# A change to a kernel

A Trainium2 kernel in raw Bass. Each change is traced through the code before it is run; then its result is given, and at the end why.

## The inputs

From the reference program:

~~~python
kernel_name = 'mk_conv_preact_d2_conv_nchw64_e97c25'
_drawn_inputs = setup_inputs
def setup_inputs(seed: int = 0):
    np.random.seed(seed)
    _w = jnp.asarray
    def _rec_inputs():
        import jax
        import jax.numpy as jnp
        _gk = jax.random.key(seed)
        x = -0.000125 + 0.9999 * jax.random.normal(jax.random.fold_in(_gk, 1), (8, 64, 256, 256), jnp.float32)
        return x
    x = _rec_inputs()
    def _L0_conv_setup():
        import jax, jax.numpy as jnp
        import numpy as np
        MODES1 = 32
        MODES2 = 32
        def _dct1_last(x):
            ext = jnp.concatenate([x, x[..., -2:0:-1]], axis=-1)
            return jnp.fft.rfft(ext, axis=-1).real.astype(x.dtype)
        def _dct1_2d(x):
            x = _dct1_last(x)
            x = jnp.swapaxes(x, -1, -2)
            x = _dct1_last(x)
            return jnp.swapaxes(x, -1, -2)
        key = jax.random.key(seed)
        k1, k2, k3 = jax.random.split(key, 3)
        B, Cin, Cout, H, W = (8, 64, 64, 256, 256)
        scale = 1.0 / (Cin * Cout)
        x = jax.random.normal(k1, (B, Cin, H, W), dtype=jnp.float32)
        weights1 = scale * jax.random.uniform(k2, (Cin, Cout, MODES1, MODES2), dtype=jnp.float32)
        weights2 = scale * jax.random.uniform(k3, (Cin, Cout, MODES1, MODES2), dtype=jnp.float32)
        return {'x': x, 'weights1': weights1, 'weights2': weights2}
    _L0_conv_all = _L0_conv_setup()
    _L0_conv_in = {k: v for k, v in _L0_conv_all.items() if k in ('weights1', 'weights2', )}
    del _L0_conv_all
    def _L1_conv_setup():
        import jax, jax.numpy as jnp
        import numpy as np
        key = jax.random.key(seed)
        k1, k2 = jax.random.split(key)
        B, H, W, D, K = (32, 64, 64, 64, 1024)
        x = jax.random.normal(k1, (B, H, W, D), dtype=jnp.float32)
        embeddings = jax.random.normal(k2, (D, K), dtype=jnp.float32) * 0.1
        return {'x': x, 'embeddings': embeddings}
    _L1_conv_all = _L1_conv_setup()
    _L1_conv_in = {k: v for k, v in _L1_conv_all.items() if k in ('embeddings', )}
    del _L1_conv_all
    return {
        "x": x,
        "L0_conv_weights1": _L0_conv_in["weights1"],
        "L0_conv_weights2": _L0_conv_in["weights2"],
        "L1_conv_embeddings": _L1_conv_in["embeddings"],
    }
def setup_inputs(seed=0):
    import zlib
    import numpy as np
    out = dict(_drawn_inputs(seed))
    spreads = {}
    factors = {'L1_conv_embeddings': 35.263}
    for name, (base, spread) in spreads.items():
        noise = np.random.default_rng([zlib.crc32(name.encode()), seed]).standard_normal(out[name].shape)
        drawn = base * np.exp(spread * noise) if base else spread * noise
        out[name] = jnp.asarray(drawn.astype(out[name].dtype))
    for name, factor in factors.items():
        out[name] = (out[name] * factor).astype(out[name].dtype)
    return out
~~~

## The kernel

This version passes the check below. Parts that the changes do not touch are left out, as marked.

~~~python
from contextlib import ExitStack
import numpy as np
import concourse.bass as bass
from concourse import mybir
ALU = mybir.AluOpType
ACT = mybir.ActivationFunctionType
AX_X = mybir.AxisListType.X
F32 = mybir.dt.float32
F16 = mybir.dt.float16
I32 = mybir.dt.int32
U32 = mybir.dt.uint32
RMAX = bass.bass_isa.ReduceOp.max
P = 128
B, C, H, W = 8, 64, 256, 256
CG = 2
NG = B * C // CG
U = 8
NI = NG // U
T2 = H // P
MX, MY = 64, 32
HALF = MX // 2 * MY
CH = 128
NCH = HALF // CH
KX = CH // MY
CB = 512 // C
NB = MY // CB
WI = 16
WO = C // WI
D = 64
K = 1024
NP = K // 2
NT = CG * H * W // D // P
PT = 7
ROW = 3 * D + 4
DC = float((2 * (H - 1)) * (2 * (W - 1)))
EPS = 1e-5
E_SCALE = 2.0 ** 14
Y_SCALE = 2.0 ** 7
ONE = 2.0 ** 15
class Group:
    def __init__(self, i, r):
        self.i, self.r = i, r
        self.n = U * i + r
        self.buf8, self.buf4, self.buf2 = r % 8, r % 4, r % 2
    def visit(self, size):
        return U // size * self.i + self.r // size
    def exists(self):
        return not isinstance(self.n, int) or 0 <= self.n < NG
def need(eng, sem, count):
    if not isinstance(count, int) or count > 0:
        eng.wait_ge(sem, count)
def program(nc, x, w1, w2, emb, c_fh, c_fw, c_ih, c_iw, c_id, c_gm, c_rm, out):
    spec = nc.dram_tensor("spec", [B, C, MX * MY], F32, kind="Internal").ap()
    mixed = nc.dram_tensor("mixed", [NG, MX, CG * MY], F32, kind="Internal").ap()
    table = nc.dram_tensor("table", [NP, ROW], F32, kind="Internal").ap()
    x_g = x.rearrange("b (g i) (p t) w -> (b g) p i (t w)", i=CG, t=T2)
    out_g = out.rearrange("b (g i) (p t) w -> (b g) p i (t w)", i=CG, t=T2)
    spec_g = spec.rearrange("b (g i) (x y) -> (b g) (i x) y", i=CG, y=MY)
    spec_c = spec.rearrange("b c m -> c b m")
    mixed_b = mixed.rearrange("(b g) x f -> b g x f", b=B)
    w_m = [w.rearrange("i o x y -> i o (x y)") for w in (w1, w2)]
    with ExitStack() as ctx:
        def sb(name, shape, dt=F32):
            return ctx.enter_context(nc.sbuf_tensor(name, shape, dt))
        def sem(name):
            return ctx.enter_context(nc.semaphore(name))
        bank = [ctx.enter_context(nc.psum_tensor(f"bank{n}", [P, 512], F32)) for n in range(8)]
# ... lines 68 to 71 left out
        ident = sb("ident", [P, P])
# ... lines 73 to 78 left out
        avg_all = sb("avg_all", [P, P])
        consts = ((fh, c_fh), (fw, c_fw), (ih, c_ih), (iw, c_iw), (ident, c_id), (gmask, c_gm), (rmask, c_rm))
        E = sb("E", [P, NP, 2])
        S = sb("S", [P, 2, NP])
# ... lines 83 to 89 left out
        sc = sb("sc", [P, 9])
        amax0, amax, inv_a, inv_s, ymul, ymulh, bscale, escale, ymuln = (sc[:, n:n + 1] for n in range(9))
        X = sb("X", [P, 8, CG * T2 * W])
# ... lines 93 to 107 left out
        taken = [0]
        def from_arena(*dims):
            size = int(np.prod(dims))
            taken[0] += size
            assert taken[0] <= 2 * C * CH
            names = "abc"[:len(dims)]
            return arena[:, taken[0] - size:taken[0]].rearrange(
                f"p ({' '.join(names)}) -> p {' '.join(names)}", **dict(zip(names, dims)))
# ... lines 116 to 118 left out
        M = sb("M", [MX, 2, CG * MY])
        Ts = sb("Ts", [CG * MY, T2 * P])
        sums = sb("sums", [P, 3])
        squares = sb("squares", [P, CG * T2 * W], F16)
        small = sb("small", [P, 8])
        mean1, delta2, ve, rs, rr, rrn, nb = (small[:, n:n + 1] for n in range(7))
        YS = sb("YS", [P, NT, 2 * D], F16)
        Y = from_arena(4, NT, D)
        t1 = sb("t1", [P, 2, NT, P], F16)
        t2 = sb("t2", [P, 2, NT, P], F16)
        R = from_arena(4, NP)
        Fm = from_arena(4, NP)
        mx = sb("mx", [P, 4])
        idx = sb("idx", [P, 2, NT, 8], U32)
        q = from_arena(2, NT, ROW)
        prod = from_arena(PT, D)
        prodv = from_arena(NT - PT, D)
        dot = sb("dot", [P, NT])
        odd = sb("odd", [P, NT], I32)
        consts_in = sem("consts_in")
        emb_in = sem("emb_in")
        held = {n: sem(f"held_{n}") for n in ("pe", "act", "dve", "pool")}
        dve_step = sem("dve_step")
# ... lines 142 to 158 left out
        o_out = [sem(f"o_out{n}") for n in range(2)]
        x_in = [sem(f"x_in{n}") for n in range(8)]
        m_in = [sem(f"m_in{n}") for n in range(2)]
        y_out = [sem(f"y_out{n}") for n in range(8)]
        gath = [sem(f"gath{n}") for n in range(4)]
        b_inv, b_t, b_conv, b_x1, b_sq, b_st, b_mean, b_delta2, b_ve, b_rs, b_rr, b_nb = (
            sem("b_" + n) for n in "inv t conv x1 sq st mean delta2 ve rs rr nb".split())
        b_y, b_yl, b_tp, b_te, b_sc, b_rl, b_ttr, b_mi, b_p, b_dot, b_red, b_sel, b_pr, b_fin = (
            sem("b_" + n) for n in "y yl tp te sc rl ttr mi p dot red sel pr fin".split())
        def hold(eng, name, count):
            if not isinstance(count, int):
                eng.sem_inc(held[name], 1)
        block = ctx.enter_context(nc.Block())
        @block.sync
        def _(sp):
            sp.dma_start(E[0:D], emb.rearrange("d (j e) -> d j e", e=2)).then_inc(emb_in, 16)
            sp.dma_start(E[D:P], emb.rearrange("d (j e) -> d j e", e=2)).then_inc(emb_in, 16)
            for tile, src in consts:
                sp.dma_start(tile[:], src).then_inc(consts_in, 16)
            def load_weights(c, v, outs=slice(0, C)):
                for n in range(2):
                    sp.dma_start(Wc[64 * n:64 * n + 64, v, outs],
                                 w_m[n][:, outs, bass.ds(c * CH, CH)]).then_inc(w_in[v], 16)
            def group_a(g):
                need(sp, a_h, g.n - 7)
                need(sp, a_bn, g.n - 7)
                sp.dma_start(X[:, g.buf8].rearrange("p (i f) -> p i f", i=CG), x_g[g.n]).then_inc(xa_in[g.buf8], 16)
            def store_a(g):
                need(sp, a_f, g.n + 1)
                sp.dma_start(spec_g[g.n], Fs[:, g.buf8]).then_inc(fs_out[g.buf8], 16)
            def body_a(i):
                for r in range(U):
                    group_a(Group(i, r))
                    if Group(i, r - 6).exists():
                        store_a(Group(i, r - 6))
            body_a(0)
# ... lines 195 to 206 left out
            def load_m(i, v):
                c = 2 * i + v
                need(sp, m_x, c - 1)
                for n in range(2):
                    sp.dma_start(Xc[64 * n:64 * n + 64, v],
                                 spec_c[:, :, bass.ds(c * CH + n * HALF, CH)]).then_inc(xs_in[v], 16)
                if not (isinstance(i, int) and i == 0):
                    need(sp, m_mm, NB * (c - 1))
                    load_weights(c, v)
# ... lines 216 to 220 left out
            def load_x(g):
                need(sp, y_out[g.buf8], 16 * g.visit(8))
                sp.dma_start(X[:, g.buf8].rearrange("p (i f) -> p i f", i=CG), x_g[g.n]).then_inc(x_in[g.buf8], 16)
            def load_modes(g):
                need(sp, b_inv, g.n - 1)
                sp.dma_start(M[:, g.buf2], mixed[g.n]).then_inc(m_in[g.buf2], 16)
            def store_y(g):
                need(sp, b_fin, g.n + 1)
                sp.dma_start(out_g[g.n], X[:, g.buf8].rearrange("p (i f) -> p i f", i=CG)).then_inc(y_out[g.buf8], 16)
            sp.wait_ge(a_h, NG)
            sp.wait_ge(a_bn, NG)
# ... lines 232 to 237 left out
            def body(i):
                for r in range(U):
                    if Group(i, r + 3).exists():
                        load_modes(Group(i, r + 3))
                    if Group(i, r - 1).exists():
                        store_y(Group(i, r - 1))
                    if Group(i, r + 5).exists():
                        load_x(Group(i, r + 5))
# ... lines 246 to 253 left out
        def _(pe):
# ... lines 255 to 266 left out
            def dct_h(g):
                need(pe, xa_in[g.buf8], 16 * (g.visit(8) + 1))
                need(pe, a_u, g.n - 1)
                xg = X[:, g.buf8].rearrange("p (i t w) -> p t i w", i=CG, t=T2)
                for t in range(T2):
                    last = nc.tensor.matmul(bank[g.buf2][0:MX], fh[:, t], xg[:, t], start=t == 0, stop=t == T2 - 1)
                last.then_inc(a_h, 1)
            def turn(g):
                need(pe, a_u, g.n + 1)
                need(pe, a_ut, g.n - 1)
                hold(pe, "pe", g.n)
                for wc in range(2):
                    for i in range(CG):
                        last = nc.tensor.transpose(bank[2 + g.buf2][:, (2 * wc + i) * MX:(2 * wc + i + 1) * MX],
                                                   Us[:, g.buf2, i * W + wc * P:i * W + (wc + 1) * P],
                                                   ident[0:MX, 0:MX])
                last.then_inc(a_tr, 1)
            def dct_w(g):
                need(pe, a_ut, g.n + 1)
                need(pe, a_f, g.n - 1)
                for wc in range(2):
                    last = nc.tensor.matmul(bank[4 + g.buf2][:, 0:MY], UTs[:, g.buf2, wc * P:(wc + 1) * P],
                                            fw[:, wc], start=wc == 0, stop=wc == 1)
                last.then_inc(a_w, 1)
            def body_a(i):
                for r in range(U):
                    dct_h(Group(i, r))
                    if Group(i, r - 2).exists():
                        dct_w(Group(i, r - 2))
                    if Group(i, r - 1).exists():
                        turn(Group(i, r - 1))
# ... lines 298 to 303 left out
            pe.wait_ge(a_mvc, NI)
            nc.tensor.matmul(bank[6][:, 0:NG], avg[:], mv_all[:, :, 0], start=True, stop=True).then_inc(s_mean, 1)
            pe.wait_ge(s_dev, 1)
            nc.tensor.matmul(bank[7][:, 0:NG], avg[:], dev_all[:], start=True, stop=True).then_inc(s_var, 1)
            pe.wait_ge(a_ut, NG)
            pe.wait_ge(a_f, NG)
            def mix(i, v):
# ... lines 311 to 313 left out
                for bk in range(NB):
                    need(pe, m_ev, NB * (c - 2) + bk + 1)
                    hold(pe, "pe", i)
                    for j in range(KX):
                        for n in range(CB):
                            m = j * MY + bk * CB + n
                            last = nc.tensor.matmul(bank[NB * v + bk][32 * j:32 * j + 2 * B, n * C:(n + 1) * C],
                                                    Xb[:, v, m], Wc[:, v, :, m], start=True, stop=True,
                                                    tile_position=(0, 32 * j))
                    last.then_inc(m_mm, 1)
# ... lines 324 to 326 left out
                for v in range(2):
                    mix(i, v)
            pe.wait_ge(m_ev, NB * NCH)
            tp = bank[7][:].bitcast(F16).rearrange("p (k f) -> p k f", k=NT // 2)
            def inverse_h(g):
                need(pe, m_in[g.buf2], 16 * (g.visit(2) + 1))
                need(pe, b_ve, g.n)
                hold(pe, "pe", g.n)
                nc.tensor.matmul(bank[6][0:CG * MY, 0:T2 * P], M[:, g.buf2], ih[:], start=True,
                                 stop=True).then_inc(b_inv, 1)
            def inverse_w(g, i):
                need(pe, x_in[g.buf8], 16 * (g.visit(8) + 1))
                need(pe, b_t, g.n + 1)
                need(pe, b_x1, 2 * g.n + i)
                nc.tensor.matmul(bank[6][:], ident[:], X[:, g.buf8, 512 * i:512 * (i + 1)], start=True, stop=False)
                rows = slice(i * MY, (i + 1) * MY)
                for t in range(T2):
                    last = nc.tensor.matmul(bank[6][:, t * W:(t + 1) * W], Ts[rows, t * P:(t + 1) * P],
                                            iw[rows], start=False, stop=t == T2 - 1)
                last.then_inc(b_conv, 1)
            def statistics(g):
                need(pe, b_sq, g.n + 1)
                nc.tensor.matmul(bank[6][:, 0:3], avg_all[:], sums[:], start=True, stop=True).then_inc(b_st, 1)
            def turn_y(g, half):
                need(pe, b_yl, g.n + 1)
                need(pe, b_te, 2 * g.n + half)
                for k in range(NT // 2):
                    last = nc.tensor.transpose(tp[:, k], YS[:, half * (NT // 2) + k], ident16[:])
                last.then_inc(b_tp, 1)
            def scores(g, k):
                n = NT * g.n + k
                if k % (NT // 2) == 0:
                    need(pe, b_te, 2 * g.n + 1 + k // (NT // 2))
                need(pe, b_ttr, n - 3)
                need(pe, b_rl, n - 1)
                for rows, tile, codes in ((P, t1, eh), (D + 3, t2, el)):
                    for e in range(2):
                        last = nc.tensor.matmul(bank[4 + k % 2 if e else k % 4][:], tile[0:rows, g.buf2, k],
                                                codes[0:rows, e], start=rows == P, stop=rows != P)
                last.then_inc(b_sc, 1)
            def body_b(i):
                for r in range(U):
                    g, one, two = Group(i, r), Group(i, r + 1), Group(i, r + 2)
                    for k in range(NT):
                        scores(g, k)
                        if two.exists():
                            if k == 0:
                                inverse_h(two)
                            if k == 3:
                                inverse_w(two, 0)
                            if k == 5:
                                inverse_w(two, 1)
                            if k == 9:
                                statistics(two)
                        if one.exists():
                            if k == 12:
                                turn_y(one, 0)
                            if k == 15:
                                turn_y(one, 1)
            for r in range(2):
                inverse_h(Group(0, r))
                inverse_w(Group(0, r), 0)
                inverse_w(Group(0, r), 1)
                statistics(Group(0, r))
            turn_y(Group(0, 0), 0)
            turn_y(Group(0, 0), 1)
            body_b(0)
            with pe.Fori(1, NI - 1) as i:
                body_b(i)
            body_b(NI - 1)
        @block.scalar
        def _(act):
            def take_u(g):
                need(act, a_h, g.n + 1)
                need(act, a_tr, g.n - 1)
                nc.scalar.copy(Us[:, g.buf2], bank[g.buf2][0:MX]).then_inc(a_u, 1)
            def take_f(g):
                need(act, a_w, g.n + 1)
                need(act, fs_out[g.buf8], 16 * g.visit(8))
                nc.scalar.copy(Fs[:, g.buf8], bank[4 + g.buf2][:, 0:MY]).then_inc(a_f, 1)
            def body_a(i):
                for r in range(U):
                    take_u(Group(i, r))
                    if Group(i, r - 2).exists():
                        take_f(Group(i, r - 2))
            body_a(0)
# ... lines 413 to 416 left out
            def take_mix(i, v):
# ... lines 418 to 427 left out
                for n in range(2):
                    for j in range(KX):
                        act.dma_start(mixed_b[:, :, bass.ds(c * KX + j + n * MX // 2, 1)],
                                      Oc[32 * j + n * B:32 * j + (n + 1) * B, v].rearrange(
                                          "b (g i) y -> b g (i y)", i=CG).unsqueeze(2)).then_inc(o_out[v], 16)
            take_mix(0, 0)
            take_mix(0, 1)
# ... lines 435 to 437 left out
            tp = bank[7][:].bitcast(F16).rearrange("p (k f) -> p k f", k=NT // 2)
            def take_t(g):
                need(act, b_inv, g.n + 1)
                need(act, b_conv, 2 * g.n)
                nc.scalar.copy(Ts[:], bank[6][0:CG * MY, 0:T2 * P]).then_inc(b_t, 1)
            def take_x(g, i):
                need(act, b_conv, 2 * g.n + i + 1)
                need(act, b_st, g.n)
                nc.scalar.activation(X[:, g.buf8, 512 * i:512 * (i + 1)], bank[6][:], ACT.Identity,
                                     accum_out=sums[:, i:i + 1]).then_inc(b_x1, 1)
            def square_sum(g):
                need(act, b_x1, 2 * g.n + 2)
                nc.scalar.activation(squares[:], X[:, g.buf8], ACT.Square, scale=-1.0,
                                     bias=mean_all[:, bass.ds(g.n, 1)], accum_out=sums[:, 2:3]).then_inc(b_sq, 1)
            def delta2_of(g):
                need(act, b_mean, g.n + 1)
                need(act, b_ve, g.n)
                hold(act, "act", g.n)
                nc.scalar.activation(delta2, mean1, ACT.Square, scale=-1.0,
                                     bias=mean_all[:, bass.ds(g.n, 1)]).then_inc(b_delta2, 1)
            def scale_of(g):
                need(act, b_rs, g.n + 1)
                need(act, b_y, g.n)
                nc.scalar.activation(rr, rs, ACT.Identity, scale=ymul)
                nc.scalar.activation(rrn, rs, ACT.Identity, scale=ymuln).then_inc(b_rr, 1)
            def bias_of(g):
                need(act, b_rr, g.n + 1)
                nc.scalar.activation(nb, mean1, ACT.Identity, scale=rrn).then_inc(b_nb, 1)
            def high_half(g):
                need(act, b_nb, g.n + 1)
                need(act, b_tp, 2 * g.n)
                xg = X[:, g.buf8].rearrange("p (k d) -> p k d", d=D)
                nc.scalar.activation(YS[:, :, 0:D], xg, ACT.Identity, bias=nb, scale=rr)
            def normalise(g):
                need(act, b_p, g.n - 3)
                need(act, b_dot, g.n - 3)
                xg = X[:, g.buf8].rearrange("p (k d) -> p k d", d=D)
                nc.scalar.activation(Y[:, g.buf4], xg, ACT.Identity, bias=nb, scale=rr).then_inc(b_y, 1)
            def take_y(g, half):
                need(act, b_tp, 2 * g.n + half + 1)
                need(act, b_sc, NT * (g.n - 1))
                ks = slice(half * (NT // 2), (half + 1) * (NT // 2))
                nc.scalar.copy(t1[:, g.buf2, ks], tp)
                nc.scalar.copy(t2[0:D, g.buf2, ks], tp[0:D]).then_inc(b_te, 1)
            def relu(g, k):
                n = NT * g.n + k
                need(act, b_sc, n + 1)
                need(act, b_ttr, n - 3)
                nc.scalar.activation(R[:, k % 4], bank[4 + k % 2][:], ACT.Relu).then_inc(b_rl, 1)
            def body_b(i):
                for r in range(U):
                    g, one, two = Group(i, r), Group(i, r + 1), Group(i, r + 2)
                    for k in range(NT):
                        relu(g, k)
                        if one.exists():
                            if k == 3:
                                scale_of(one)
                            if k == 4:
                                bias_of(one)
                            if k == 7:
                                high_half(one)
                            if k == 8:
                                normalise(one)
                            if k == 13:
                                take_y(one, 0)
                            if k == 15:
                                take_y(one, 1)
                        if two.exists():
                            if k == 1:
                                take_t(two)
                            if k == 3:
                                take_x(two, 0)
                            if k == 5:
                                take_x(two, 1)
                            if k == 6:
                                square_sum(two)
                            if k == 13:
                                delta2_of(two)
            act.wait_ge(codes_ready, 1)
            for r in range(2):
                take_t(Group(0, r))
                take_x(Group(0, r), 0)
                take_x(Group(0, r), 1)
                square_sum(Group(0, r))
                delta2_of(Group(0, r))
                if r == 0:
                    scale_of(Group(0, 0))
                    bias_of(Group(0, 0))
                    high_half(Group(0, 0))
                    normalise(Group(0, 0))
            take_y(Group(0, 0), 0)
            take_y(Group(0, 0), 1)
            body_b(0)
            with act.Fori(1, NI - 1) as i:
                body_b(i)
            body_b(NI - 1)
        @block.vector
        def _(dve):
            steps = [0]
            def then(ins):
                steps[0] += 1
                ins.then_inc(dve_step, 1)
                dve.wait_ge(dve_step, steps[0])
            V = nc.vector
            V.memset(avg[:], 1.0 / P)
            V.memset(avg_all[:], 1.0 / (P * CG * T2 * W))
            V.memset(ones[:], 1.0)
            V.memset(mhalf[:], -0.5)
# ... lines 546 to 548 left out
            dve.wait_ge(consts_in, 16 * len(consts))
            V.tensor_copy(ident16[:], ident[:]).then_inc(ids_ready, 1)
            dve.wait_ge(emb_in, 32)
            Ef = E[:].rearrange("p j e -> p (j e)")
            V.tensor_reduce(amax0, Ef, AX_X, ALU.max, apply_absolute_value=True).then_inc(amax_in, 1)
            V.tensor_tensor(S2[:].rearrange("p e j -> p j e"), E[:], E[:], ALU.mult).then_inc(esq_in, 1)
            dve.wait_ge(amax_all, 1)
            then(V.tensor_scalar(amax, amax, 1e-30, None, ALU.max))
# ... lines 557 to 593 left out
            def stats(g):
                need(dve, xa_in[g.buf8], 16 * (g.visit(8) + 1))
                for n in range(2):
                    last = V.bn_stats(st[:, g.buf8, n], X[:, g.buf8, 512 * n:512 * (n + 1)])
                last.then_inc(a_bn, 1)
            def join(g):
                need(dve, a_bn, g.n + 1)
                need(dve, a_mvc, g.visit(8))
                hold(dve, "dve", g.n)
                V.bn_aggr(mvs[:, g.buf8], st[:, g.buf8]).then_inc(a_mv, 1)
            def take_ut(g):
                need(dve, a_tr, g.n + 1)
                need(dve, a_w, g.n - 1)
                V.tensor_copy(UTs[:, g.buf2], bank[2 + g.buf2][:, 0:256]).then_inc(a_ut, 1)
            def body_a(i):
                for r in range(U):
                    stats(Group(i, r))
                    if Group(i, r - 1).exists():
                        take_ut(Group(i, r - 1))
                    join(Group(i, r))
                need(dve, a_mv, U * (i + 1))
                V.tensor_copy(mv_all[:, bass.ds(U * i, U), :], mvs[:]).then_inc(a_mvc, 1)
# ... lines 616 to 622 left out
            then(V.tensor_tensor(dev_all[:], dev_all[:], dev_all[:], ALU.mult))
            V.tensor_tensor(dev_all[:], dev_all[:], mv_all[:, :, 1], ALU.add).then_inc(s_dev, 1)
            gm = gmask[:].unsqueeze(1).broadcast_to([P, B, C // CG])
            then(V.tensor_tensor(sel8[:], mean_all[:].rearrange("p (b g) -> p b g", b=B), gm, ALU.mult))
            then(V.tensor_reduce(m_c[:], sel8[:], AX_X, ALU.add))
            dve.wait_ge(s_var, 1)
            then(V.tensor_tensor(sel8[:], bank[7][:, 0:NG].rearrange("p (b g) -> p b g", b=B), gm, ALU.mult))
            then(V.tensor_reduce(v_c[:], sel8[:], AX_X, ALU.add))
            V.tensor_scalar(v_c[:], v_c[:], EPS, None, ALU.add).then_inc(s_ve, 1)
            dve.wait_ge(s_rstd, 1)
            then(V.scalar_tensor_tensor(dc_fix[:], m_c[0:C], DC, r_c[0:C], ALU.mult, ALU.mult))
            def scale(i, v):
                c = 2 * i + v
                need(dve, xs_in[v], 32 * (i + 1))
                need(dve, m_mm, NB * (c - 1))
                for n in range(2):
                    half = slice(64 * n, 64 * n + 64)
                    last = V.tensor_tensor(Xb[half, v, :, n * B:(n + 1) * B],
                                           Xc[half, v].rearrange("p b m -> p m b"),
                                           r_c[half].unsqueeze(1).broadcast_to([64, CH, B]), ALU.mult)
                if isinstance(i, int) and c == 0:
                    then(last)
                    last = V.tensor_tensor(Xb[0:C, v, 0, 0:B], Xb[0:C, v, 0, 0:B], dc_fix[:], ALU.subtract)
                last.then_inc(m_x, 1)
            scale(0, 0)
            scale(0, 1)
            with dve.Fori(1, NCH // 2) as i:
                for v in range(2):
                    scale(i, v)
            def mean_of(g):
                need(dve, b_st, g.n + 1)
                need(dve, b_nb, g.n)
                V.tensor_reduce(mean1, bank[6][:, 0:2], AX_X, ALU.add).then_inc(b_mean, 1)
            def variance_of(g):
                need(dve, b_delta2, g.n + 1)
                V.scalar_tensor_tensor(ve, bank[6][:, 2:3], EPS, delta2, ALU.add, ALU.subtract).then_inc(b_ve, 1)
            def best(g, k):
                n = NT * g.n + k
                need(dve, b_rl, n + 1)
                need(dve, b_mi, n - 3)
                need(dve, b_ttr, n)
                hold(dve, "dve", g.n)
                V.tensor_tensor_reduce(out=Fm[:, k % 4], in0=bank[k % 4][:], in1=R[:, k % 4], scale=1.0,
                                       scalar=-3.0e38, op0=ALU.add, op1=ALU.max,
                                       accum_out=mx[:, k % 4:k % 4 + 1]).then_inc(b_ttr, 1)
            def find(g, k):
                if k == 0:
                    two = Group(g.i, g.r - 2)
                    need(dve, gath[two.buf4], 16 * NT * (two.visit(4) + 1))
                    hold(dve, "dve", g.n)
                V.max_index(idx[:, g.buf2, k], mx[:, k % 4:k % 4 + 1].broadcast_to([P, 8]),
                            Fm[:, k % 4]).then_inc(b_mi, 1)
            def dot_of(g, n):
                k = PT + n
                if n == 0:
                    need(dve, gath[g.buf4], 16 * NT * (g.visit(4) + 1))
                    need(dve, b_sel, g.n)
                    hold(dve, "dve", g.n)
                ins = V.tensor_tensor_reduce(out=prodv[:, n], in0=q[:, g.buf2, k, 2 * D:3 * D], in1=Y[:, g.buf4, k],
                                             scale=1.0, scalar=0.0, op0=ALU.mult, op1=ALU.add,
                                             accum_out=dot[:, k:k + 1])
                if k == NT - 1:
                    ins.then_inc(b_dot, 1)
            def sum_products(g):
                need(dve, b_p, g.n + 1)
                V.tensor_reduce(dot[:, 0:PT], prod[:], AX_X, ALU.add).then_inc(b_red, 1)
            def choose(g):
                need(dve, b_red, g.n + 1)
                need(dve, b_dot, g.n + 1)
                V.tensor_tensor(odd[:], dot[:], q[:, g.buf2, :, 3 * D], ALU.is_gt).then_inc(b_sel, 1)
            def settle(g):
                need(dve, b_sel, g.n + 1)
                hold(dve, "dve", g.n)
                V.copy_predicated(q[:, g.buf2, :, 0:D], odd[:].unsqueeze(2).broadcast_to([P, NT, D]),
                                  q[:, g.buf2, :, D:2 * D]).then_inc(b_pr, 1)
            def small_step(g, k, at):
                before, two = Group(g.i, g.r - 1), Group(g.i, g.r + 2)
                slot = 2 * k + at
                if before.exists():
                    if 10 <= slot < 10 + NT - PT:
                        dot_of(before, slot - 10)
                    if slot == 10 + NT - PT:
                        sum_products(before)
                    if slot == 11 + NT - PT:
                        choose(before)
                    if slot == 12 + NT - PT:
                        settle(before)
                if two.exists():
                    if slot == 16:
                        mean_of(two)
                    if slot == 24:
                        variance_of(two)
            def body_b(i):
                for r in range(U):
                    g, before = Group(i, r), Group(i, r - 1)
                    for k in range(NT):
                        best(g, k)
                        small_step(g, k, 0)
                        if k > 0:
                            find(g, k - 1)
                        elif before.exists():
                            find(before, NT - 1)
                        small_step(g, k, 1)
            for r in range(2):
# ... lines 727 to 729 left out
            with dve.Fori(1, NI - 1) as i:
                body_b(i)
            body_b(NI - 1)
            last = Group(NI - 1, U - 1)
            dve.wait_ge(b_ttr, NT * NG)
            find(last, NT - 1)
            for n in range(NT - PT):
                dot_of(last, n)
            sum_products(last)
            choose(last)
            settle(last)
        @block.gpsimd
        def _(pool):
            G = nc.gpsimd
# ... lines 744 to 747 left out
            def inverse_deviation(g):
                need(pool, b_ve, g.n + 1)
                need(pool, b_rr, g.n)
                G.tensor_tensor(rs, ve, mhalf[:, 0:1], ALU.pow).then_inc(b_rs, 1)
            def low_half(g):
                need(pool, b_y, g.n + 1)
                G.tensor_tensor(YS[:, :, D:2 * D], Y[:, g.buf4], YS[:, :, 0:D], ALU.subtract).then_inc(b_yl, 1)
            def gather(g, k):
                need(pool, b_mi, NT * g.n + k + 1)
                if k == 0:
                    need(pool, b_fin, g.n - 1)
                hold(pool, "pool", g.n)
                G.indirect_dma_start(out=q[:, g.buf2, k], out_offset=None, in_=table,
                                     in_offset=bass.IndirectOffsetOnAxis(ap=idx[:, g.buf2, k, 0:1], axis=0)
                                     ).then_inc(gath[g.buf4], 16)
            def products(g):
                need(pool, gath[g.buf4], 16 * NT * (g.visit(4) + 1))
                need(pool, b_red, g.n)
                G.tensor_tensor(prod[:], q[:, g.buf2, 0:PT, 2 * D:3 * D], Y[:, g.buf4, 0:PT], ALU.mult).then_inc(b_p, 1)
            def finish(g):
                need(pool, b_pr, g.n + 1)
                xg = X[:, g.buf8].rearrange("p (k d) -> p k d", d=D)
                G.tensor_tensor(xg, xg, q[:, g.buf2, :, 0:D], ALU.add).then_inc(b_fin, 1)
            def body_b(i):
                for r in range(U):
                    g, before = Group(i, r), Group(i, r - 1)
                    one, two = Group(i, r + 1), Group(i, r + 2)
                    for k in range(NT):
                        gather(g, k)
                        if before.exists():
                            if k == 3:
                                products(before)
                            if k == 10:
                                finish(before)
                        if one.exists() and k == 6:
                            low_half(one)
                        if two.exists() and k == 13:
                            inverse_deviation(two)
            pool.wait_ge(tab_out, 16)
            inverse_deviation(Group(0, 0))
            low_half(Group(0, 0))
            inverse_deviation(Group(0, 1))
            body_b(0)
# ... lines 791 to 795 left out
def shape_constants():
    def cosines(freq, pos, n, weight_of):
        ends = (weight_of == 0) | (weight_of == n - 1)
        return np.cos(np.pi * np.multiply.outer(pos, freq) / (n - 1)) * np.where(ends, 1.0, 2.0)
# ... lines 800 to 805 left out
    iw = np.tile(cosines(ky, w, W, ky[None, :]).T, (CG, 1))
    gm = (np.arange(P)[:, None] % C) // CG == np.arange(C // CG)[None, :]
    rm = np.arange(P)[:, None] == D + np.arange(3)[None, :]
    return [np.ascontiguousarray(a, dtype=np.float32) for a in (fh, fw, ih, iw, np.eye(P), gm, rm)]
def kernel(x, L0_conv_weights1, L0_conv_weights2, L1_conv_embeddings):
    import concourse.bacc as bacc
    from concourse.bass_utils import run_bass_kernel_spmd
    nc = bacc.Bacc("TRN2", target_bir_lowering=False, num_devices=1)
    given = [x, L0_conv_weights1, L0_conv_weights2, L1_conv_embeddings] + shape_constants()
    names = ["x", "w1", "w2", "emb", "c_fh", "c_fw", "c_ih", "c_iw", "c_id", "c_gm", "c_rm"]
    arrays = {n: np.ascontiguousarray(a) for n, a in zip(names, given)}
    args = [nc.dram_tensor(n, a.shape, F32, kind="ExternalInput").ap() for n, a in arrays.items()]
    args.append(nc.dram_tensor("y", (B, C, H, W), F32, kind="ExternalOutput").ap())
    program(nc, *args)
    return run_bass_kernel_spmd(nc, [arrays], core_ids=[0]).results[0]["y"]
~~~

## The check

Each version is built for the chip and then run in the instruction-level simulator with its race detector on. The run must end, and the outputs must be finite and agree with the reference within bounds. A version can fail by a data race, a semaphore race, a deadlock, NaN or inf, wrong values, a read of memory that it has not written, or a refusal by the build. The simulator fills memory that was never written with NaN and refuses most reads of bytes that still belong to an earlier tile. The race detector takes semaphore waits and drains, with what follows from them, as order. Queue order serves between TensorE's matmuls and transposes, except in the row-tile case below; on another engine it does not order a compute instruction's write after an earlier compute instruction's read, whatever the distance. It also counts as data races, when nothing orders them, two engines on one PSUM bank and 32-partition quadrant, reads included; two matmuls from different row tiles of one tiling mode into one bank and quadrant; and two Pool instructions in which different Q7 cores both read or both write the same 16 partitions, the cores being counted from each operand's start partition. A wait on an engine's compute instruction covers its earlier compute instructions. Most reads of SBUF or PSUM bytes last written under another tensor's name are refused, padding included.

## Change 1, to the kernel above

~~~diff
--- before.py
+++ after.py
@@ -30,8 +30,8 @@
 K = 1024
 NP = K // 2
 NT = CG * H * W // D // P
-PT = 7
 ROW = 3 * D + 4
+SUMS = 508
 DC = float((2 * (H - 1)) * (2 * (W - 1)))
 EPS = 1e-5
 E_SCALE = 2.0 ** 14
@@ -131,8 +131,7 @@
         mx = sb("mx", [P, 4])
         idx = sb("idx", [P, 2, NT, 8], U32)
         q = from_arena(2, NT, ROW)
-        prod = from_arena(PT, D)
-        prodv = from_arena(NT - PT, D)
+        prod = from_arena(NT, D)
         dot = sb("dot", [P, NT])
         odd = sb("odd", [P, NT], I32)
         consts_in = sem("consts_in")
@@ -163,8 +162,8 @@
         gath = [sem(f"gath{n}") for n in range(4)]
         b_inv, b_t, b_conv, b_x1, b_sq, b_st, b_mean, b_delta2, b_ve, b_rs, b_rr, b_nb = (
             sem("b_" + n) for n in "inv t conv x1 sq st mean delta2 ve rs rr nb".split())
-        b_y, b_yl, b_tp, b_te, b_sc, b_rl, b_ttr, b_mi, b_p, b_dot, b_red, b_sel, b_pr, b_fin = (
-            sem("b_" + n) for n in "y yl tp te sc rl ttr mi p dot red sel pr fin".split())
+        b_y, b_yl, b_tp, b_te, b_sc, b_rl, b_ttr, b_mi, b_p, b_red, b_sel, b_pr, b_fin = (
+            sem("b_" + n) for n in "y yl tp te sc rl ttr mi p red sel pr fin".split())
         def hold(eng, name, count):
             if not isinstance(count, int):
                 eng.sem_inc(held[name], 1)
@@ -330,15 +329,19 @@
             tp = bank[7][:].bitcast(F16).rearrange("p (k f) -> p k f", k=NT // 2)
             def inverse_h(g):
                 need(pe, m_in[g.buf2], 16 * (g.visit(2) + 1))
-                need(pe, b_ve, g.n)
+                need(pe, b_x1, 2 * g.n)
                 hold(pe, "pe", g.n)
                 nc.tensor.matmul(bank[6][0:CG * MY, 0:T2 * P], M[:, g.buf2], ih[:], start=True,
                                  stop=True).then_inc(b_inv, 1)
+            def add_x(g, i):
+                if i == 0:
+                    need(pe, b_ve, g.n)
+                    need(pe, x_in[g.buf8], 16 * (g.visit(8) + 1))
+                    need(pe, b_t, g.n + 1)
+                else:
+                    need(pe, b_x1, 2 * g.n + 1)
+                nc.tensor.matmul(bank[6][:], ident[:], X[:, g.buf8, 512 * i:512 * (i + 1)], start=True, stop=False)
             def inverse_w(g, i):
-                need(pe, x_in[g.buf8], 16 * (g.visit(8) + 1))
-                need(pe, b_t, g.n + 1)
-                need(pe, b_x1, 2 * g.n + i)
-                nc.tensor.matmul(bank[6][:], ident[:], X[:, g.buf8, 512 * i:512 * (i + 1)], start=True, stop=False)
                 rows = slice(i * MY, (i + 1) * MY)
                 for t in range(T2):
                     last = nc.tensor.matmul(bank[6][:, t * W:(t + 1) * W], Ts[rows, t * P:(t + 1) * P],
@@ -346,7 +349,7 @@
                 last.then_inc(b_conv, 1)
             def statistics(g):
                 need(pe, b_sq, g.n + 1)
-                nc.tensor.matmul(bank[6][:, 0:3], avg_all[:], sums[:], start=True, stop=True).then_inc(b_st, 1)
+                nc.tensor.matmul(bank[6][:, SUMS:SUMS + 3], avg_all[:], sums[:], start=True, stop=True).then_inc(b_st, 1)
             def turn_y(g, half):
                 need(pe, b_yl, g.n + 1)
                 need(pe, b_te, 2 * g.n + half)
@@ -366,28 +369,34 @@
                 last.then_inc(b_sc, 1)
             def body_b(i):
                 for r in range(U):
-                    g, one, two = Group(i, r), Group(i, r + 1), Group(i, r + 2)
+                    g, one, two, three = (Group(i, r + n) for n in range(4))
                     for k in range(NT):
                         scores(g, k)
                         if two.exists():
                             if k == 0:
-                                inverse_h(two)
-                            if k == 3:
+                                add_x(two, 0)
+                            if k == 1:
                                 inverse_w(two, 0)
+                            if k == 4:
+                                add_x(two, 1)
                             if k == 5:
                                 inverse_w(two, 1)
                             if k == 9:
                                 statistics(two)
                         if one.exists():
-                            if k == 12:
+                            if k == 10:
                                 turn_y(one, 0)
-                            if k == 15:
+                            if k == 13:
                                 turn_y(one, 1)
+                        if three.exists() and k == 12:
+                            inverse_h(three)
             for r in range(2):
                 inverse_h(Group(0, r))
-                inverse_w(Group(0, r), 0)
-                inverse_w(Group(0, r), 1)
+                for n in range(CG):
+                    add_x(Group(0, r), n)
+                    inverse_w(Group(0, r), n)
                 statistics(Group(0, r))
+            inverse_h(Group(0, 2))
             turn_y(Group(0, 0), 0)
             turn_y(Group(0, 0), 1)
             body_b(0)
@@ -470,7 +479,6 @@
                 nc.scalar.activation(YS[:, :, 0:D], xg, ACT.Identity, bias=nb, scale=rr)
             def normalise(g):
                 need(act, b_p, g.n - 3)
-                need(act, b_dot, g.n - 3)
                 xg = X[:, g.buf8].rearrange("p (k d) -> p k d", d=D)
                 nc.scalar.activation(Y[:, g.buf4], xg, ACT.Identity, bias=nb, scale=rr).then_inc(b_y, 1)
             def take_y(g, half):
@@ -478,6 +486,8 @@
                 need(act, b_sc, NT * (g.n - 1))
                 ks = slice(half * (NT // 2), (half + 1) * (NT // 2))
                 nc.scalar.copy(t1[:, g.buf2, ks], tp)
+            def take_yh(g, half):
+                ks = slice(half * (NT // 2), (half + 1) * (NT // 2))
                 nc.scalar.copy(t2[0:D, g.buf2, ks], tp[0:D]).then_inc(b_te, 1)
             def relu(g, k):
                 n = NT * g.n + k
@@ -486,33 +496,37 @@
                 nc.scalar.activation(R[:, k % 4], bank[4 + k % 2][:], ACT.Relu).then_inc(b_rl, 1)
             def body_b(i):
                 for r in range(U):
-                    g, one, two = Group(i, r), Group(i, r + 1), Group(i, r + 2)
+                    g, one, two, three = (Group(i, r + n) for n in range(4))
                     for k in range(NT):
                         relu(g, k)
                         if one.exists():
+                            if k == 1:
+                                scale_of(one)
+                            if k == 2:
+                                bias_of(one)
                             if k == 3:
-                                scale_of(one)
-                            if k == 4:
-                                bias_of(one)
+                                high_half(one)
+                            if k == 5:
+                                normalise(one)
+                            if k == 11:
+                                take_y(one, 0)
+                            if k == 12:
+                                take_yh(one, 0)
+                            if k == 14:
+                                take_y(one, 1)
+                            if k == 15:
+                                take_yh(one, 1)
+                        if two.exists():
+                            if k == 2:
+                                take_x(two, 0)
+                            if k == 6:
+                                take_x(two, 1)
                             if k == 7:
-                                high_half(one)
-                            if k == 8:
-                                normalise(one)
-                            if k == 13:
-                                take_y(one, 0)
-                            if k == 15:
-                                take_y(one, 1)
-                        if two.exists():
-                            if k == 1:
-                                take_t(two)
-                            if k == 3:
-                                take_x(two, 0)
-                            if k == 5:
-                                take_x(two, 1)
-                            if k == 6:
                                 square_sum(two)
                             if k == 13:
                                 delta2_of(two)
+                        if three.exists() and k == 14:
+                            take_t(three)
             act.wait_ge(codes_ready, 1)
             for r in range(2):
                 take_t(Group(0, r))
@@ -525,8 +539,10 @@
                     bias_of(Group(0, 0))
                     high_half(Group(0, 0))
                     normalise(Group(0, 0))
-            take_y(Group(0, 0), 0)
-            take_y(Group(0, 0), 1)
+            take_t(Group(0, 2))
+            for half in range(2):
+                take_y(Group(0, 0), half)
+                take_yh(Group(0, 0), half)
             body_b(0)
             with act.Fori(1, NI - 1) as i:
                 body_b(i)
@@ -652,10 +668,10 @@
             def mean_of(g):
                 need(dve, b_st, g.n + 1)
                 need(dve, b_nb, g.n)
-                V.tensor_reduce(mean1, bank[6][:, 0:2], AX_X, ALU.add).then_inc(b_mean, 1)
+                V.tensor_reduce(mean1, bank[6][:, SUMS:SUMS + 2], AX_X, ALU.add).then_inc(b_mean, 1)
             def variance_of(g):
                 need(dve, b_delta2, g.n + 1)
-                V.scalar_tensor_tensor(ve, bank[6][:, 2:3], EPS, delta2, ALU.add, ALU.subtract).then_inc(b_ve, 1)
+                V.scalar_tensor_tensor(ve, bank[6][:, SUMS + 2:SUMS + 3], EPS, delta2, ALU.add, ALU.subtract).then_inc(b_ve, 1)
             def best(g, k):
                 n = NT * g.n + k
                 need(dve, b_rl, n + 1)
@@ -672,23 +688,11 @@
                     hold(dve, "dve", g.n)
                 V.max_index(idx[:, g.buf2, k], mx[:, k % 4:k % 4 + 1].broadcast_to([P, 8]),
                             Fm[:, k % 4]).then_inc(b_mi, 1)
-            def dot_of(g, n):
-                k = PT + n
-                if n == 0:
-                    need(dve, gath[g.buf4], 16 * NT * (g.visit(4) + 1))
-                    need(dve, b_sel, g.n)
-                    hold(dve, "dve", g.n)
-                ins = V.tensor_tensor_reduce(out=prodv[:, n], in0=q[:, g.buf2, k, 2 * D:3 * D], in1=Y[:, g.buf4, k],
-                                             scale=1.0, scalar=0.0, op0=ALU.mult, op1=ALU.add,
-                                             accum_out=dot[:, k:k + 1])
-                if k == NT - 1:
-                    ins.then_inc(b_dot, 1)
             def sum_products(g):
                 need(dve, b_p, g.n + 1)
-                V.tensor_reduce(dot[:, 0:PT], prod[:], AX_X, ALU.add).then_inc(b_red, 1)
+                V.tensor_reduce(dot[:], prod[:], AX_X, ALU.add).then_inc(b_red, 1)
             def choose(g):
                 need(dve, b_red, g.n + 1)
-                need(dve, b_dot, g.n + 1)
                 V.tensor_tensor(odd[:], dot[:], q[:, g.buf2, :, 3 * D], ALU.is_gt).then_inc(b_sel, 1)
             def settle(g):
                 need(dve, b_sel, g.n + 1)
@@ -699,18 +703,16 @@
                 before, two = Group(g.i, g.r - 1), Group(g.i, g.r + 2)
                 slot = 2 * k + at
                 if before.exists():
-                    if 10 <= slot < 10 + NT - PT:
-                        dot_of(before, slot - 10)
-                    if slot == 10 + NT - PT:
+                    if slot == 20:
                         sum_products(before)
-                    if slot == 11 + NT - PT:
+                    if slot == 22:
                         choose(before)
-                    if slot == 12 + NT - PT:
+                    if slot == 24:
                         settle(before)
                 if two.exists():
-                    if slot == 16:
+                    if slot == 18:
                         mean_of(two)
-                    if slot == 24:
+                    if slot == 23:
                         variance_of(two)
             def body_b(i):
                 for r in range(U):
@@ -733,8 +735,6 @@
             last = Group(NI - 1, U - 1)
             dve.wait_ge(b_ttr, NT * NG)
             find(last, NT - 1)
-            for n in range(NT - PT):
-                dot_of(last, n)
             sum_products(last)
             choose(last)
             settle(last)
@@ -763,7 +763,7 @@
             def products(g):
                 need(pool, gath[g.buf4], 16 * NT * (g.visit(4) + 1))
                 need(pool, b_red, g.n)
-                G.tensor_tensor(prod[:], q[:, g.buf2, 0:PT, 2 * D:3 * D], Y[:, g.buf4, 0:PT], ALU.mult).then_inc(b_p, 1)
+                G.tensor_tensor(prod[:], q[:, g.buf2, :, 2 * D:3 * D], Y[:, g.buf4], ALU.mult).then_inc(b_p, 1)
             def finish(g):
                 need(pool, b_pr, g.n + 1)
                 xg = X[:, g.buf8].rearrange("p (k d) -> p k d", d=D)
@@ -775,13 +775,13 @@
                     for k in range(NT):
                         gather(g, k)
                         if before.exists():
-                            if k == 3:
+                            if k == 5:
                                 products(before)
-                            if k == 10:
+                            if k == 13:
                                 finish(before)
-                        if one.exists() and k == 6:
+                        if one.exists() and k == 3:
                             low_half(one)
-                        if two.exists() and k == 13:
+                        if two.exists() and k == 12:
                             inverse_deviation(two)
             pool.wait_ge(tab_out, 16)
             inverse_deviation(Group(0, 0))
~~~

### Trace

1. Hunks, in order.
 - Constants: `PT` goes, `SUMS = 508` arrives.
 - Arena: `prod` becomes `(NT, D)`, `prodv` goes.
 - Semaphores: `b_dot` goes.
 - PE: `inverse_h` waits on `b_x1` instead of `b_ve`. `add_x` is split off `inverse_w` and takes its waits. `statistics` writes bank 6 columns 508:511. The `body_b` positions move, with `inverse_h(three)` at k=12. The prologue gains `inverse_h(Group(0, 2))`.
 - ACT: `normalise` loses a wait, `take_y` is split, positions move, and `take_t(three)` sits at k=14.
 - DVE: `mean_of` and `variance_of` read at `SUMS`. `dot_of` goes, `sum_products` covers all of `dot`, and the slots move.
 - Pool: `products` covers 16 k, and positions move.

2. Arena. Printed claims are Y 4·16·64 = 4096, R 4·512 = 2048, Fm 2048, q 2·16·196 = 6272 and prod 16·64 = 1024. The sum is 15488 floats, below the asserted 2·64·128 = 16384. The old pair was 7·64 + 9·64 = 1024, so the total is the same.

3. Dot product. `products(g)` multiplies `q[:, g.buf2, :, 2 * D:3 * D]` by `Y[:, g.buf4]`, both [P,16,64], in SBUF on Pool, which is legal. It waits for all gathers of g and for `b_red` ≥ g.n, which protects `prod` from the previous reduce. `sum_products` writes all 16 columns of `dot`. Does it overwrite `dot` before the previous `choose` has read it? For g it waits on `b_p` ≥ g+1. `settle(g-1)` waited on `b_sel` ≥ g earlier on the same engine, so the read is over. `choose(g)` waits on `b_red`. The `odd` write follows `settle(g-1)`: `products(g)` comes after `finish(g-1)` on Pool, and that waited on `b_pr` ≥ g. Closed.

4. Y reuse. `normalise(g)` waits on `b_p` ≥ g-3, so the product of group g-4 is finished, and DVE no longer reads Y. `low_half(g-4)` is earlier on Pool than `products(g-4)`, so the same wait covers it. The removed `b_dot` wait protected only the removed reader.

5. `take_y` split. `take_y(one,0)` at k=11 waits for `b_tp` ≥ 2·one+1 and `take_yh(one,0)` at k=12 increments `b_te`. That increment covers the earlier t1 copy. `turn_y(one,1)` at PE k=13 waits on `b_te` ≥ 2·one+1, so bank 7 is not overwritten early. `scores(one, 0)` waits for the first half and `scores(one, 8)` for the second. Both halves are served.

6. Possible cycle. DVE `variance_of(two)` is at slot 23, after `best(g,11)`. It needs `delta2_of(two)`, which ACT issues after `relu(g,13)`. That relu needs `scores(g,13)` and `b_ttr` ≥ 16g+10, which is `best(g,9)`. `scores(g,13)` needs `b_ttr` ≥ 16g+10 and `b_rl` ≥ 16g+12, which is `relu(g,11)`. All of these precede the blocked DVE point. ACT at k=11 needs `turn_y(one,0)`, which needs `low_half(one)` at Pool k=3, and that needs only `find(g,3)`. `inverse_h(three)` needs `m_in`; its load waits on `b_inv` ≥ three-1, meaning `inverse_h(one)`, which is long done. No cycle appears.

7. Later waits. Pool `inverse_deviation(two)` at k=12 waits for slot 23, and `gather(g,12)` before it waits for `find(g,12)` at DVE k=13. DVE slots 24 and 25 there are `settle(before)`, needing `b_sel` from slot 22, and `find(g,11)`. Neither needs the Pool point. `finish(before)` at k=13 follows slot 24. Slot 20 needs `products(before)` at Pool k=5, which needs `find(g,5)`. These resolve.

8. Bank 6 accumulation. `add_x(two,0)` has start=True over the full bank, and `inverse_w(two,0)` follows with start=False at PE k=1; only `scores` in other banks comes between. The same holds for k=4 and 5. `statistics` starts after `b_sq`, when both `take_x` are over. `inverse_h(three)` clears written bits in quadrants 0 and 1 but leaves the data in columns 508:511, as the Trainium skill's PSUM page states for such a start. The values of the sums therefore survive. The first `add_x` that overwrites them waits on `b_ve` ≥ g.n.

9. Who else is on bank 6 when `inverse_h(three)` writes partitions 0..63? Its new wait is `need(pe, b_x1, 2 * g.n)`, which proves only that both `take_x(two)` calls are over. DVE reads bank 6 twice: `mean_of(two)` at slot 18 and `variance_of(two)` at slot 23. Both cover 128 partitions and so include quadrants 0 and 1.

10. `variance_of(two)` against the PE write, steady state: the write precedes `scores(g,13)` on PE, `relu(g,13)` waits for that, `delta2_of(two)` follows on ACT, and `variance_of` waits on `b_delta2`. Ordered.

11. `mean_of(two)` against the PE write: slot 18 is k=9, after `best(g,9)`. Before the write, `scores(g,12)` waits on `b_ttr` ≥ 16g+12-3 = 16g+9, which is `best(g,8)`, one short of slot 18. Its `b_rl` ≥ 16g+11 means `relu(g,10)`, which itself waits for `b_ttr` ≥ 16g+7. `turn_y(one,0)` waits on `b_yl` and `b_te` for one, not two. `m_in` waits on `b_inv`. No path runs through `b_mean` of two. In the other direction `mean_of` waits only on `b_st` and `b_nb`, and `b_st` was raised at PE k=9, before the write. Nothing orders the two accesses. For g=0: PE may write group 3's inverse at count 9 of `b_ttr` while DVE reads the sums of group 2.

12. ACT against DVE: `take_t(three)` at ACT k=14 reads `bank[6][0:CG * MY, ...]`. `relu(g,14)` before it requires `b_ttr` ≥ 16g+11, which is `best(g,10)`, while `variance_of(two)` comes after `best(g,11)`. `take_t` waits on `b_inv` and `b_conv` only. It follows `delta2_of` on ACT, the very event that frees `variance_of`, so both reads become ready together. Two engines reading one bank and quadrant count as a race in this check. The PSUM page of the Trainium skill reports that disjoint columns do not help and that read against read collides as well.

13. Prologue: PE issues `statistics(Group(0, 0))` then `inverse_h(Group(0, 1))`, which needs `b_x1` ≥ 2, already met. The DVE prologue lines are left out, but `add_x(Group(0,1),0)` needs `b_ve` ≥ 1, so group 0's mean and variance must be read about there. The old wait on `b_ve` held `inverse_h` back; the new one does not. Printed steps 11 and 12 already establish the same fault without those lines.

14. Weighing: the arena, the dot product path, the split copy and the deadlock suspicion all close. The column move to 508 preserves the sums' bytes but not exclusive use of the bank by quadrant. Unordered PE-write/DVE-read and ACT-read/DVE-read pairs on bank 6 recur every group, likely first in the prologue. The forecast is a data race reported by the detector, ahead of any wrong value.

Verdict before the run: it fails with a data race (chance of passing: 4 in 100).

### Result

The version failed with a data race.

~~~text
PsumBankConflict: PSUM bank conflict (core 0): DVE READ(bank6) and the earlier PE WRITE(bank6) both use PSUM bank 6, partitions 0-31, and nothing orders them: the earlier instruction is PE instruction #3093 and engine DVE is only synchronized with PE instructions through #3092.
Prior Instruction I-1615 :  PE Matmult wait:S[b_x1]>=2 out=[dt.float32@bank6_set:[[512, 64], [1, 256]]] in=[dt.float32@ih_set:[[256, 64], [1, 256]], dt.float32@M_set+64:[[128, 64], [1, 64]]] start_tensor_calc=True stop_tensor_calc=True tile_size=(64, 64) tile_position=(0, 0)  update:S[b_inv]++1
Current Instruction I-8252 : DVE TensorReduce wait:S[b_st]>=1 out=[dt.float32@small_set:[[8, 128], [1, 1]]] in=[dt.float32@bank6_set+508:[[512, 128], [1, 2]]] op=AluOpType.add axis=AxisListType.X  update:S[b_mean]++1
~~~

## Trying a fix

Step 13 found it: I-1615, PE #3093, is prologue `inverse_h(Group(0, 1))` at `b_x1` ≥ 2; I-8252 is `mean_of(Group(0, 0))`, synchronized only through #3092. Restore the `b_ve` wait; at k=12 it would deadlock against `scores(g,13)`, so move the call to k=13.

~~~diff
--- before.py
+++ after.py
@@ -330,5 +330,5 @@
             def inverse_h(g):
                 need(pe, m_in[g.buf2], 16 * (g.visit(2) + 1))
-                need(pe, b_x1, 2 * g.n)
+                need(pe, b_ve, g.n)
                 hold(pe, "pe", g.n)
                 nc.tensor.matmul(bank[6][0:CG * MY, 0:T2 * P], M[:, g.buf2], ih[:], start=True,
@@ -389,5 +389,5 @@
                             if k == 13:
                                 turn_y(one, 1)
-                        if three.exists() and k == 12:
+                        if three.exists() and k == 13:
                             inverse_h(three)
             for r in range(2):
~~~

`b_ve` ≥ g.n follows both DVE reads of the preceding group, and `take_t` inherits that order through `b_inv`. The new risk is deadlock: `variance_of(two)` needs `delta2_of(two)` after `relu(g,13)`, hence `scores(g,13)`, now issued first. `scores(g,13)` needs only `best(g,9)` and `relu(g,11)`, before slot 23. `take_t(three)` at k=14 still follows. The left-out DVE prologue likely supplies both variances; a hidden second fault remains possible. Chance of passing: 88 in 100.

The patched version passed the check.

The run confirms the cure, prologue and loop included; the patched version was not run on a chip. It gives up starting `inverse_h` before the two DVE reads are over, and one step of the hoist; the position k == 13 was not tested alone. `needs only` in the forecast holds for the waits of `scores(g,13)`: `statistics(two)` and `turn_y(one, 0)` stand ahead on PE. That the DVE prologue supplies both variances was a guess at left-out lines; the run bears it out, since `inverse_h(Group(0, 2))` waits for `b_ve` ≥ 2 before the loop. The `b_ve` wait in `add_x` is now redundant.

## Why change 1 failed

The rule is in the check text: two engines on one PSUM bank and 32-partition quadrant need order, whichever columns they use. Before the change `need(pe, b_ve, g.n)` in `inverse_h` supplied it; the change moved that wait to `add_x`, after the write. The Trainium skill's PSUM page reports the same for the chip: an error status and wrong reads. A chip would meet this when the two accesses overlap in time.

The trace in hindsight. The forecast was right. Step 9 decided it, and step 11 proved it for the loop. Step 13 named the reported pair but leaned on left-out DVE prologue lines; the message settles it.

- Step 6: `needs only find(g,3)` is false. `low_half` also waits on `b_y` ≥ g.n + 1 of its group, raised by `normalise(one)` at ACT k=5. That resolves too.
- Step 7: `DVE slots 24 and 25 there are` is inexact. `find(g,11)` holds no slot: it stands between slots 24 and 25, and slot 25 is empty. The conclusion stands.
- Step 12: `both reads become ready together` is overstated. `relu(g,14)` and `take_y(one,1)` stand before `take_t(three)`. They add no order after `variance_of`, so by the code the race holds; no run reported that pair.
- Step 14: `recur every group` is false. `three.exists()` fails for groups 253 to 255.

The patched version lacks that second race too: `take_t` waits on `b_inv`, which now follows `b_ve`.

To carry over. When a PSUM write is hoisted to an earlier point or its wait is exchanged, list every access to that bank and quadrant by other engines, reads and writes, and check that each is ordered before or after the write; moving the live values to other columns of the bank orders nothing.
